# A change to a kernel

A Trainium2 kernel in raw Bass. Each change is traced through the code before it is run; then its result is given, and at the end why.

## The inputs

From the reference program:

~~~python
kernel_name = 'mk_adj_ffn_d1_adj_r2_5cd2df'
~~~

The reference program's inputs, by name, type and shape:

~~~text
x: float32 [8, 1024, 128]
adj: int32 [1024, 1024]
L0_gnn_Wq: float32 [128, 128]
L0_gnn_bq: float32 [128]
L0_gnn_Wk: float32 [128, 128]
L0_gnn_bk: float32 [128]
L0_gnn_Wv: float32 [128, 128]
L0_gnn_bv: float32 [128]
L0_gnn_Wo: float32 [128, 128]
L0_gnn_bo: float32 [128]
L0_gnn_gamma: float32 [128]
L0_gnn_beta: float32 [128]
L0_ffn_Wg: float32 [128, 8]
L0_ffn_bg: float32 [8]
L0_ffn_W1: float32 [8, 128, 256]
L0_ffn_b1: float32 [8, 256]
L0_ffn_W2: float32 [8, 256, 128]
L0_ffn_b2: float32 [8, 128]
~~~

## The kernel

This version passes the check below. Parts that the changes do not touch are left out, as marked.

~~~python
from contextlib import ExitStack
import numpy as np
import concourse.bass as bass
from concourse import mybir
F32 = mybir.dt.float32
BF16 = mybir.dt.bfloat16
I32 = mybir.dt.int32
U32 = mybir.dt.uint32
ALU = mybir.AluOpType
ACT = mybir.ActivationFunctionType
AXIS = mybir.AxisListType
P = 128
BATCH, SEQ, D = 8, 1024, 128
HEADS, DH = 4, 32
EXPERTS, HIDDEN = 8, 256
BLOCK = 512
TILES = BLOCK // P
TOKENS = BATCH * SEQ
BLOCKS = TOKENS // BLOCK
CHUNKS = SEQ // P
STEPS = BLOCKS * CHUNKS
# ... lines 22 to 26 left out
E_RING = 3
PARTS = 12
FIRST = -3
PAIRS = [(a, b) for a in range(EXPERTS) for b in range(a + 1, EXPERTS)]
NP = len(PAIRS)
# ... lines 32 to 34 left out
ID_AT = 2 * D
NOWHERE = 1 << 20
FFN_TILES = (TOKENS + NP * (P - 1)) // P
# ... lines 38 to 41 left out
    return (v + 1) * TILES - NP * (P - 1) // P
GROUPS = [(12, 0, sure(12)), (14, sure(12), sure(14)), (15, sure(14), sure(15)), (15, sure(15), FFN_TILES)]
REST = len(GROUPS) - 1
GROUP_OF = {at: g for g, (_, at, _) in enumerate(GROUPS)}
# ... lines 46 to 52 stand in the diff
def code_of(a, b):
    return float(SPREAD[a] + SPREAD[b])
def need(eng, sem, value):
    if value > 0:
        eng.wait_ge(sem, value)
def is_block(u):
    return 0 <= u < BLOCKS
def done(u):
    return min(max(u + 1, 0), BLOCKS)
def graph_transformer_layer(nc, x, adjT, wqT, bq, wkT, bk, wvT, bv, woT, bo, gamma, beta,
                            wg, bg, w1, b1T, w2, b2, out):
    ctx = ExitStack()
    with ctx:
# ... lines 66 to 80 left out
        one_row = sb("one_row", [1, P])
# ... lines 82 to 90 left out
        W_Q, W_K, W_V, W_O = range(4)
# ... lines 92 to 133 left out
        NG = len(GROUPS)
        n_row = sb("n_row", [1, NG, NP])
        pad_at = sb("pad_at", [1, NP], I32)
        offsets_i = sb("offsets_i", [1, 3, NP], I32)
        offsets_row = sb("offsets_row", [1, 3, NP])
        offsets = sb("offsets", [NP, 3])
        home_i = sb("home_i", [NP, 1], I32)
        home = sb("home", [NP, 1])
        tri_pairs = sb("tri_pairs", [NP, NP])
# ... lines 143 to 146 left out
        n_col, tiles_col, t_col, end_col, begin_col, left_col, fit_col, base_col = (
            sb(name, [NP, NG]) for name in ("n_col", "tiles_col", "t_col", "end_col", "begin_col", "left_col",
# ... lines 149 to 154 left out
        ln = {}
        for n in ("1", "2", "3"):
            ln[n] = dict(stats=sb(f"ln{n}_stats", [P, TILES, 6]), mv=sb(f"ln{n}_mv", [P, TILES, 3]),
                         minus=sb(f"ln{n}_minus", [P, TILES, 1]), var=sb(f"ln{n}_var", [P, TILES, 1]),
                         rstd=sb(f"ln{n}_rstd", [P, TILES, 1]), shift=sb(f"ln{n}_shift", [P, TILES, 1]),
                         s_stats=sem(f"ln{n}_stats_ready"), s_mv=sem(f"ln{n}_mv_ready"),
                         s_minus=sem(f"ln{n}_minus_ready"), s_var=sem(f"ln{n}_var_ready"),
                         s_rstd=sem(f"ln{n}_rstd_ready"), s_shift=sem(f"ln{n}_shift_ready"),
                         s_out=sem(f"ln{n}_out_ready"))
        scores_ps = bank("scores_ps", [P, HEADS, BLOCK])
# ... lines 165 to 170 stand in the diff
        xt_at = [B2_SPAN + k * ROW for k in range(XT_RING)]
        e_flat = e[:].rearrange("p a b c -> p (a b c)")
        xT_at = [k * P for k in range(XN_RING)]
        hid_at = [xT_at[-1] + P + k * 4 * P for k in range(H_RING)]
        o_at = [hid_at[-1] + 4 * P + k * D for k in range(O_RING)]
        wc_at = [k * 2 * WAY_IN for k in range(W_RING)]
        x2b_at = [W_RING * 2 * WAY_IN + k * D for k in range(2)]
# ... lines 178 to 180 left out
        rows_loaded = sem("rows_loaded")
# ... lines 182 to 185 left out
        consts_ready = sem("consts_ready")
# ... lines 187 to 209 left out
        proj_filled = sem("proj_filled")
        xn2T_filled, xn2T_ready = sem("xn2T_filled"), sem("xn2T_ready")
        gate_filled, gate_drained = sem("gate_filled"), sem("gate_drained")
        rank_filled, ranks_ready = sem("rank_filled"), sem("ranks_ready")
# ... lines 214 to 221 left out
        one_hot_ready = sem("one_hot_ready")
# ... lines 223 to 231 left out
        n_col_filled, n_col_ready = sem("n_col_filled"), sem("n_col_ready")
        over_ready, tiles_ready, t_col_ready = sem("over_ready"), sem("tiles_ready"), sem("t_col_ready")
        end_filled, end_ready, begin_ready = sem("end_filled"), sem("end_ready"), sem("begin_ready")
        inside_ready, owner_ready = sem("inside_ready"), sem("owner_ready")
        left_ready, fit_ready, done_ready = sem("left_ready"), sem("fit_ready"), sem("done_ready")
        table_filled, table_ready = sem("table_filled"), sem("table_ready")
# ... lines 238 to 250 left out
        def _(sp):
# ... lines 252 to 270 left out
            for k, b in enumerate((gamma, beta)):
                sp.dma_start(rows[:, k, :], row(b, D)).then_inc(rows_loaded, 16)
            sp.dma_start(wg_in[:], wg).then_inc(rows_loaded, 16)
            sp.dma_start(bg_in[:, 0, :], row(bg, EXPERTS)).then_inc(rows_loaded, 16)
            sp.dma_start(b2_rep[:], b2.rearrange("(a e) d -> a e d", a=1).to_broadcast([P, EXPERTS, D]))\
                .then_inc(rows_loaded, 16)
# ... lines 277 to 296 left out
            sp.wait_ge(q_filled, BLOCKS)
            sp.wait_ge(ctx_ready, STEPS - CHUNKS)
            n_padded = 0
            for i in range(FFN_TILES):
                if i in GROUP_OF:
                    g = GROUP_OF[i]
                    sp.wait_ge(table_ready, g + 1)
                    for k in range(3):
                        sp.wait_ge(scattered[k], 16 * TILES * len(range(k, GROUPS[g][0] + 1, 3)))
# ... lines 306 to 321 left out
        def _(pe):
            def scores(s):
# ... lines 324 to 329 left out
                for h in range(HEADS):
                    rows_of = slice(DH * h, DH * (h + 1))
                    ins = pe.matmul(scores_ps[:, h, :], kT[u // 2 % 2][rows_of, j * P:(j + 1) * P],
                                    qT[u % 3][rows_of, :], start=True, stop=True)
                ins.then_inc(score_ready, 1)
            def context(s):
# ... lines 336 to 340 left out
                for h in range(HEADS):
                    rows_of = slice(DH * h, DH * (h + 1))
                    ins = pe.matmul(ctx_ps[rows_of, :], v_sb[u // 2 % 2][:, j, rows_of], e[:, s % E_RING, h, :],
                                    start=True, stop=True)
                ins.then_inc(ctx_ready, 1)
                if j == 0:
                    need(pe, z_turned, u)
                for h in range(HEADS):
                    rows_of = slice(DH * h, DH * (h + 1))
                    ins = pe.matmul(z_ps[rows_of, :], one_column[:, j, :], e[:, s % E_RING, h, :],
                                    start=j == 0, stop=j == CHUNKS - 1, skip_group_check=True)
                ins.then_inc(z_added, 1)
            def turn_xn(v):
                pe.wait_ge(ln["1"]["s_out"], v + 1)
                need(pe, one_hot_ready, done(v - 5))
                for t in range(TILES):
                    ins = pe.transpose(job_ps[0][:, t * P:(t + 1) * P], xn[:, v % 2, t, :], ident[:])
                ins.then_inc(xnT_filled, 1)
            def keys(v):
                pe.wait_ge(xnT_bo_ready, v + 1)
                pe.matmul(job_ps[0][:], w_proj[:, W_K, :], xnT[:, v % 2, :], start=True, stop=True)\
                    .then_inc(k_filled, 1)
            def values(v):
                pe.wait_ge(k_ready, v + 1)
                for t in range(TILES):
                    cols = slice(t * P, (t + 1) * P)
                    ins = pe.matmul(job_ps[0][:, cols], xnT[:, v % 2, cols], w_proj[:, W_V, :], start=True, stop=True)
                ins.then_inc(v_filled, 1)
            def queries(v):
                pe.wait_ge(v_ready, v + 1)
# ... lines 371 to 376 stand in the diff
                    ins = pe.transpose(job_ps[0][:, t * P:(t + 1) * P], x_rows[:, v % 3, t, 0:D], ident[:])
                ins.then_inc(xn2T_filled, 1)
            def gate(v):
                pe.wait_ge(xn2T_ready, v + 1)
                if v == 0:
                    pe.wait_ge(gates_spread, 1)
                for t in range(TILES):
                    ins = pe.matmul(job_ps[0][:, t * SPAN:(t + 1) * SPAN], xn2T[:, t * P:(t + 1) * P], wg_sb[:],
                                    start=True, stop=True)
                ins.then_inc(gate_filled, 1)
            def rank(v):
                pe.wait_ge(one_hot_ready, v + 1)
                if v == 15:
                    pe.wait_ge(table_ready, 2)
                need(pe, ln["2"]["s_out"], done(v + 1))
                to = job_ps[1][:, 0:(TILES + 1) * NP].rearrange("p (t n) -> p t n", n=NP)
                pe.matmul(to[:, 0:TILES, :], tri[:], one_hot[:], start=True, stop=False, skip_group_check=True)
                pe.matmul(to[:, TILES, :], all_ones[:], one_hot[:, TILES - 1, :], start=False, stop=False,
                          skip_group_check=True)
                for t in range(TILES - 1):
                    pe.matmul(to[:, t + 1:TILES + 1, :], all_ones[:],
                              one_hot[:, t:t + 1, :].to_broadcast([P, TILES - t, NP]),
                              start=False, stop=False, skip_group_check=True)
                if v == 0:
                    pe.wait_ge(ranks_begun, 1)
                before = first_rank[0:1] if v == 0 else totals[:, (v - 1) % 2]
                pe.matmul(to[:], one_row[:], before.to_broadcast([1, TILES + 1, NP]), start=False, stop=True,
                          skip_group_check=True).then_inc(rank_filled, 1)
# ... lines 405 to 412 stand in the diff
                    pe.matmul(job_ps[1][:, cols], ctxT[:, cols], w_proj[:, W_O, :], start=True, stop=False)
                    ins = pe.matmul(job_ps[1][:, cols], xnT_bo[:, v % 4, cols], ident[:], start=False, stop=True)
                ins.then_inc(proj_filled, 1)
# ... lines 416 to 435 stand in the diff
                    ins = pe.matmul(to[:, 1 + k, :], offsets[:, k:k + 1], owner[:, g, 0:n], start=True, stop=True)
                ins.then_inc(table_filled, 1)
            def turn_tile(i):
                r = i % XT_RING
                pe.wait_ge(xt_loaded[r], 16 * (i // XT_RING + 1))
                need(pe, xt_turned, i - 1)
                if i == 0:
                    pe.wait_ge(clipped, STEPS)
                pe.transpose(scores_ps[:, 2 + i % 2, 0:P], near[:, xt_at[r]:xt_at[r] + D], ident[:])\
                    .then_inc(xt_filled, 1)
            def first_product(i):
                pe.wait_ge(xt_turned, i + 1)
                need(pe, hidden_ready, 4 * (i - 1))
                xT = e_flat[:, xT_at[i % XN_RING]:xT_at[i % XN_RING] + P]
                for k in range(4):
# ... lines 451 to 453 left out
                    ins = pe.matmul(scores_ps[:, i % 2, k * P:(k + 1) * P], part_flat[:, at:at + P], xT,
                                    start=True, stop=True)
                ins.then_inc(hidden_pre, 1)
            ways_out = {}
            def load_ways_out(i):
                if i in GROUP_OF:
                    pe.wait_ge(table_ready, GROUP_OF[i] + 1)
                if i == 0:
                    pe.wait_ge(experts_loaded, 16 * 4)
                _, ways_out[i] = nc.values_load_multi_w_load_instructions(
                    table[0:1, i, 1:3], engines=(mybir.EngineType.PE,), min_val=0, max_val=(EXPERTS - 1) * WIDE,
                    skip_runtime_bounds_check_because="a tile has one pair or none, and these are its constants")
            def second_product(i):
                to = (ctx_ps, z_ps)[i % 2][:, 0:D]
                need(pe, o_ready, i - 1)
                if i == 0:
                    pe.wait_ge(ctx_turned, STEPS)
                if i == 1:
                    pe.wait_ge(z_turned, BLOCKS)
                for k in range(4):
                    pe.wait_ge(hidden_ready, 4 * i + k + 1)
                    h_at = hid_at[i % H_RING] + k * P
                    w_out = experts[:, WAY_IN + k % 2 * D:WAY_IN + k % 2 * D + (EXPERTS - 1) * WIDE + D]
                    ins = pe.matmul(to, e_flat[:, h_at:h_at + P], w_out[:, bass.ds(ways_out[i][k // 2], D)],
                                    start=k == 0, stop=k == 3)
                ins.then_inc(y_ready, 1)
            pe.wait_ge(ident_ready, 1)
            pe.wait_ge(proj_loaded, 16 * 8)
            pe.matmul(job_ps[1][:, 0:1], w_proj[:, W_O, :], bv_sb[:], start=True, stop=True).then_inc(bias_filled, 1)
            for u in range(FIRST, BLOCKS + 1):
                for j in range(CHUNKS if u < BLOCKS else LAG):
                    s = u * CHUNKS + j
                    if s == 0:
                        pe.wait_ge(consts_ready, 1)
                    if 0 <= s < STEPS:
# ... lines 489 to 543 stand in the diff
                    load_ways_out(k - 2)
                if 1 <= k <= FFN_TILES:
                    first_product(k - 1)
# ... lines 547 to 549 left out
        def _(act):
            def exponentials(s):
                act.wait_ge(clipped, s + 1)
                every = e[:, s % E_RING]
                nc.scalar.activation(every, every, ACT.Exp, scale=SCORE_SCALE).then_inc(exp_done, 1)
            def normalise(l, v, dst, src):
                act.wait_ge(l["s_shift"], v + 1)
                for t in range(TILES):
                    ins = nc.scalar.activation(dst[:, t, :], src[:, t, :], ACT.Identity, bias=l["shift"][:, t, :],
                                               scale=l["rstd"][:, t, :])
                ins.then_inc(l["s_out"], 1)
            def normalise_x(v):
                need(act, xnT_filled, v - 1)
                normalise(ln["1"], v, xn[:, v % 2], x_in[:, v % 2])
            def normalise_proj(v):
                need(act, x2_ready, v)
                normalise(ln["2"], v, n2, job_ps[1][:].rearrange("p (t d) -> p t d", d=D))
            def normalise_x2(v):
                normalise(ln["3"], v, x_rows[:, v % 3, :, 0:D], x_rows[:, v % 3, :, D:2 * D])
            def drain_xnT(v):
                act.wait_ge(xnT_filled, v + 1)
                nc.scalar.activation(xnT[:, v % 2, :], job_ps[0][:], ACT.Copy)
                need(act, proj_filled, done(v - 4))
# ... lines 573 to 581 left out
            def drain_v(v):
                act.wait_ge(v_filled, v + 1)
                need(act, ctx_ready, CHUNKS * 2 * (v // 2 - 1))
                nc.scalar.activation(v_sb[v // 2 % 2][:, v % 2 * TILES:(v % 2 + 1) * TILES, :],
                                     job_ps[0][:].rearrange("p (t d) -> p t d", d=D), ACT.Copy).then_inc(v_ready, 1)
            def drain_q(v):
                act.wait_ge(q_filled, v + 1)
                need(act, clipped, CHUNKS * (v - 2))
                nc.scalar.activation(qT[v % 3], job_ps[0][:], ACT.Identity, bias=bq_sb[:, 0:1])\
                    .then_inc(q_ready, 1)
            def drain_xn2T(v):
                act.wait_ge(xn2T_filled, v + 1)
                need(act, gate_filled, v)
                nc.scalar.activation(xn2T[:], job_ps[0][:], ACT.Copy).then_inc(xn2T_ready, 1)
            def drain_turned(i):
                act.wait_ge(xt_filled, i + 1)
                need(act, hidden_pre, i - XN_RING + 1)
# ... lines 599 to 601 left out
            def gelus(i):
                need(act, y_ready, i - H_RING + 1)
# ... lines 604 to 610 left out
            act.wait_ge(ident_ready, 1)
            for u in range(FIRST, BLOCKS + 1):
                for j in range(CHUNKS if u < BLOCKS else LAG):
# ... lines 614 to 646 stand in the diff
                if 1 <= k <= FFN_TILES:
                    gelus(k - 1)
        @block.vector
        def _(dve):
            def statistics(l, v, src):
                need(dve, l["s_out"], v)
                for t in range(TILES):
                    ins = dve.bn_stats(l["stats"][:, t, :], src[:, t, :])
                ins.then_inc(l["s_stats"], 1)
                dve.wait_ge(l["s_stats"], v + 1)
                for t in range(TILES):
                    ins = dve.bn_aggr(l["mv"][:, t, 0:2], l["stats"][:, t, :])
                ins.then_inc(l["s_mv"], 1)
                dve.wait_ge(l["s_mv"], v + 1)
                if v == 0:
                    dve.wait_ge(ident_ready, 1)
                dve.tensor_reduce(l["var"][:, :, 0], l["mv"][:, :, 1:3], AXIS.X, ALU.add).then_inc(l["s_var"], 1)
# ... lines 664 to 669 left out
            def clip(s):
# ... lines 671 to 675 left out
                need(dve, z_added, s - E_RING + 1)
                to = bound[:, u % 2, j:j + 1, :].to_broadcast([P, HEADS, BLOCK])
# ... lines 678 to 694 left out
            def scale_last(j):
                at = (CHUNKS * (BLOCKS - 1) + j) % PARTS
                pair = ctx_part[:, at:at + 2]
                dve.wait_ge(z_inverted, BLOCKS)
# ... lines 699 to 701 left out
            def add_last(j):
                v = BLOCKS - 1
                to, at = ctx_sum[:, v % 2], (CHUNKS * v + j) % PARTS
                if j < CHUNKS // 2:
                    dve.wait_ge(ctx_scaled, CHUNKS // 2 * v + j // 2 + 1)
                else:
                    dve.wait_ge(last_scaled, (j - CHUNKS // 2) // 2 + 1)
                if j == 1:
                    need(dve, ctxT_ready, v - 1)
                    first = ctx_part[:, at - 1]
                else:
                    dve.wait_ge(ctx_added, (CHUNKS - 1) * v + j - 1)
                    first = to
                dve.tensor_tensor(to, first, ctx_part[:, at], ALU.add).then_inc(ctx_added, 1)
# ... lines 716 to 719 left out
            def choose(v):
                dve.wait_ge(gate_filled, v + 1)
                if v == 0:
                    dve.wait_ge(gates_spread, 1)
                dve.tensor_tensor(gates[:], job_ps[0][:, 0:TILES * SPAN].rearrange("p (t e) -> p t e", e=SPAN),
                                  bg_row[:].to_broadcast([P, TILES, SPAN]), ALU.add).then_inc(gate_drained, 1)
                dve.wait_ge(gate_drained, v + 1)
                for t in range(TILES):
                    ins = dve.max(best[:, t, :], gates[:, t, :])
                ins.then_inc(best_ready, 1)
                dve.wait_ge(best_ready, v + 1)
                for t in range(TILES):
                    ins = dve.max_index(best_at[:, t, :], best[:, t, :], gates[:, t, :])
                ins.then_inc(best_at_ready, 1)
                dve.wait_ge(best_at_ready, v + 1)
                code = job_ps[0][:, 2 * P:2 * P + TILES].rearrange("p (t a) -> p t a", a=1)
                dve.tensor_reduce(code[:, :, 0], best_at[:, :, 0:2], AXIS.X, ALU.add).then_inc(code_ready, 1)
                dve.wait_ge(code_ready, v + 1)
                need(dve, rank_filled, v)
                dve.tensor_tensor(one_hot[:], code.to_broadcast([P, TILES, NP]),
                                  code_table[:].to_broadcast([P, TILES, NP]), ALU.is_equal).then_inc(one_hot_ready, 1)
            def place(v):
                dve.wait_ge(rank_filled, v + 1)
                ranks = job_ps[1][:, 0:(TILES + 1) * NP].rearrange("p (t n) -> p t n", n=NP)
                dve.tensor_tensor(own_rank[:], ranks[:, 0:TILES, :], one_hot[:], ALU.mult).then_inc(own_rank_ready, 1)
                dve.tensor_copy(totals[:, v % 2, 0, :], ranks[0:1, TILES, :]).then_inc(ranks_ready, 1)
                dve.wait_ge(own_rank_ready, v + 1)
                if v >= 2:
                    dve.wait_ge(scattered[(v - 2) % 3], 16 * TILES * ((v - 2) // 3 + 1))
                with nc.allow_low_precision(reason="a slot is a whole number below 2**24"):
                    dve.tensor_reduce(slot[:, v % 2, :], own_rank[:], AXIS.X, ALU.add).then_inc(slot_ready, 1)
            def sum_biases(a):
                if a == 0:
                    dve.wait_ge(rows_loaded, 16 * 5)
                    dve.wait_ge(clipped, STEPS - CHUNKS)
                    dve.wait_ge(ctx_ready, STEPS - 2 * CHUNKS)
                    dve.wait_ge(ln["1"]["s_out"], BLOCKS)
                at, n = PAIRS.index((a, a + 1)), EXPERTS - 1 - a
                dve.tensor_tensor(b2_pair[:, at * D:(at + n) * D].rearrange("p (n d) -> p n d", d=D),
                                  b2_rep[:, a + 1:EXPERTS, :], b2_rep[:, a:a + 1, :].to_broadcast([P, n, D]),
                                  ALU.add).then_inc(b2_paired, 1)
            def count_rows(g):
                v = GROUPS[g][0]
                last = totals[:, v % 2, 0, :]
                dve.wait_ge(ranks_ready, v + 1)
                if g == REST:
                    dve.tensor_copy(pad_at[:], last).then_inc(pad_at_ready, 1)
                dve.tensor_tensor(n_row[:, g, :], last, first_rank[0:1, 0, :], ALU.subtract).then_inc(n_row_ready, 1)
            def count_tiles(g):
# ... lines 769 to 776 stand in the diff
                dve.wait_ge(over_ready, g + 1)
                dve.tensor_reduce(tiles_col[:, one], over[:, g, :], AXIS.X, ALU.add).then_inc(tiles_ready, 1)
                dve.wait_ge(tiles_ready, g + 1)
                need(dve, done_ready, g)
                dve.tensor_tensor(t_col[:, one], tiles_col[:, one], done_col[:, one], ALU.subtract)\
                    .then_inc(t_col_ready, 1)
# ... lines 783 to 789 stand in the diff
                dve.tensor_scalar(inside[:, g, 0:n], count_f[:, 0:n], end_col[:, one], None, ALU.is_lt)\
                    .then_inc(inside_ready, 1)
                dve.wait_ge(begin_ready, g + 1)
                dve.wait_ge(inside_ready, g + 1)
                dve.scalar_tensor_tensor(out=owner[:, g, 0:n], in0=count_f[:, 0:n], scalar=begin_col[:, one],
                                         in1=inside[:, g, 0:n], op0=ALU.is_ge, op1=ALU.mult)
                dve.scalar_tensor_tensor(out=base_col[:, one], in0=done_col[:, one], scalar=begin_col[:, one],
                                         in1=home[:], op0=ALU.subtract, op1=ALU.add).then_inc(owner_ready, 1)
                if g < REST:
                    dve.tensor_scalar(left_col[:, one], begin_col[:, one], -1.0, float(n), ALU.mult, ALU.add)\
                        .then_inc(left_ready, 1)
                    dve.wait_ge(left_ready, g + 1)
                    dve.scalar_tensor_tensor(out=fit_col[:, one], in0=left_col[:, one], scalar=0.0, in1=t_col[:, one],
                                             op0=ALU.max, op1=ALU.min).then_inc(fit_ready, 1)
                    dve.wait_ge(fit_ready, g + 1)
                    dve.tensor_tensor(done_col[:, g + 1:g + 2], done_col[:, one], fit_col[:, one], ALU.add)\
                        .then_inc(done_ready, 1)
            def write_table(g):
# ... lines 808 to 814 stand in the diff
            offsets_of = {}
            def copy_weights(i):
                if i == 0:
                    dve.wait_ge(clipped, STEPS)
                    dve.wait_ge(experts_loaded, 16 * 4)
                if i in GROUP_OF:
                    dve.wait_ge(table_ready, GROUP_OF[i] + 1)
                _, offsets_of[i] = nc.values_load_multi_w_load_instructions(
                    table[0:1, i, 1:4], engines=(mybir.EngineType.DVE,), min_val=0, max_val=(EXPERTS - 1) * WIDE,
                    skip_runtime_bounds_check_because="a tile has one pair or none, and these are its constants")
                need(dve, y_ready, i - W_RING + 1)
# ... lines 826 to 829 left out
            def add_bias(i):
                x2_at, at = xt_at[i % XT_RING] + D, x2b_at[i % 2]
                dve.wait_ge(xt_filled, i + 1)
                need(dve, o_ready, i - 1)
                if i == 0:
                    dve.wait_ge(b2_paired, EXPERTS - 1)
                dve.tensor_tensor(part_flat[:, at:at + D], near[:, x2_at:x2_at + D],
                                  b2_pair[:, bass.ds(offsets_of[i][2], D)], ALU.add).then_inc(x2b_ready, 1)
            def finish(i):
# ... lines 839 to 843 left out
                dve.tensor_tensor(e_flat[:, at:at + D], (ctx_ps, z_ps)[i % 2][:, 0:D],
                                  part_flat[:, x2b_at[i % 2]:x2b_at[i % 2] + D], ALU.add).then_inc(o_ready, 1)
            for u in range(FIRST, BLOCKS + 1):
                for j in range(CHUNKS if u < BLOCKS else LAG):
# ... lines 848 to 852 left out
                    if 0 <= s - LAG < STEPS:
                        turn(s - LAG)
                    if u == FIRST and j == 0:
# ... lines 856 to 904 stand in the diff
                        add_last(n)
                    turn_sum(15)
# ... lines 907 to 938 stand in the diff
                    add_bias(k - 2)
                    finish(k - 2)
        @block.gpsimd
        def _(pool):
# ... lines 943 to 945 left out
            for n in ("1", "2", "3"):
                nc.gpsimd.memset(ln[n]["mv"][:, :, 2:3], LN_EPS)
            nc.gpsimd.memset(one_row[:], 1.0)
            nc.gpsimd.memset(one_column[:], 0.0)
            nc.gpsimd.memset(tri[:], 1.0)
            nc.gpsimd.memset(tri_pairs[:], 1.0)
# ... lines 952 to 959 left out
            def pool_consts():
# ... lines 961 to 964 left out
                nc.gpsimd.affine_select(out=tri_pairs[:], in_=tri_pairs[:], compare_op=ALU.is_ge, fill=0.0, base=0,
# ... lines 966 to 986 left out
                nc.gpsimd.memset(one_row[:, 0:1], 1.0).then_inc(consts_ready, 1)
# ... lines 988 to 996 left out
            def root(l, v):
                pool.wait_ge(l["s_var"], v + 1)
                need(pool, l["s_out"], v)
                nc.gpsimd.tensor_tensor(l["minus"][:], l["mv"][:, :, 0:1], minus_one[:], ALU.mult)\
                    .then_inc(l["s_minus"], 1)
                nc.gpsimd.tensor_tensor(l["rstd"][:], l["var"][:], minus_half[:], ALU.pow).then_inc(l["s_rstd"], 1)
                pool.wait_ge(l["s_minus"], v + 1)
                pool.wait_ge(l["s_rstd"], v + 1)
                nc.gpsimd.tensor_tensor(l["shift"][:], l["minus"][:], l["rstd"][:], ALU.mult).then_inc(l["s_shift"], 1)
            def scatter(v, tiles=range(TILES)):
                pool.wait_ge(slot_ready, v + 1)
                pool.wait_ge(ln["3"]["s_out"], v + 1)
                pool.wait_ge(id_ready, v + 1)
                for t in tiles:
                    nc.gpsimd.indirect_dma_start(
                        out=sorted_rows, out_offset=bass.IndirectOffsetOnAxis(ap=slot[:, v % 2, t:t + 1], axis=0),
                        in_=x_rows[:, v % 3, t, :], in_offset=None).then_inc(scattered[v % 3], 16)
            def add_residual(v):
                if v >= 3:
                    pool.wait_ge(scattered[v % 3], 16 * TILES * (v // 3))
                nc.gpsimd.iota(x_rows_u[:, v % 3, :, ID_AT:ID_AT + 1], [[P, TILES], [1, 1]], base=v * BLOCK,
                               channel_multiplier=1).then_inc(id_ready, 1)
                pool.wait_ge(ln["2"]["s_out"], v + 1)
                nc.gpsimd.tensor_tensor(n2[:], n2[:], gamma_row, ALU.mult).then_inc(gamma_done, 1)
                pool.wait_ge(gamma_done, v + 1)
                pool.wait_ge(beta_added, v + 1)
                nc.gpsimd.tensor_tensor(x_rows[:, v % 3, :, D:2 * D], n2[:], x_post[:, v % 2], ALU.add)\
                    .then_inc(x2_ready, 1)
# ... lines 1025 to 1027 left out
            def scale(v, j):
                if j == 0:
                    pool.wait_ge(z_inverted, v + 1)
                    pool.wait_ge(ctx_turned, CHUNKS * (v + 1))
                at = (CHUNKS * v + j) % PARTS
                pair = ctx_part[:, at:at + 2]
                nc.gpsimd.tensor_tensor(pair, pair, z_inv[:, v % 2, j:j + 2].to_broadcast([P, 2, SQUARES, DH]),
                                        ALU.mult).then_inc(ctx_scaled, 1)
            def add_context(v, j):
                to, at = ctx_sum[:, v % 2], (CHUNKS * v + j) % PARTS
                pool.wait_ge(ctx_scaled, CHUNKS // 2 * v + j // 2 + 1)
                if j == 1:
                    need(pool, ctxT_ready, v - 1)
                    first = ctx_part[:, at - 1]
                else:
                    pool.wait_ge(ctx_added, (CHUNKS - 1) * v + j - 1)
                    first = to
                nc.gpsimd.tensor_tensor(to, first, ctx_part[:, at], ALU.add).then_inc(ctx_added, 1)
# ... lines 1046 to 1048 left out
            def store(i):
                pool.wait_ge(o_ready, i + 1)
                r = i % XT_RING
                at, id_at = o_at[i % O_RING], xt_at[r] + ID_AT
                nc.gpsimd.indirect_dma_start(
                    out=out_rows, out_offset=bass.IndirectOffsetOnAxis(ap=near_u[:, id_at:id_at + 1], axis=0),
# ... lines 1055 to 1078 stand in the diff
                    pool_consts()
                if u == -1:
                    prepare_bounds()
                    pool.wait_ge(rows_loaded, 16 * 5)
                    for k, at in enumerate(SPREAD):
                        nc.gpsimd.tensor_copy(wg_sb[:, at:at + 1], wg_in[:, k:k + 1])
                        ins = nc.gpsimd.tensor_copy(bg_row[:, :, at:at + 1], bg_in[:, :, k:k + 1])
                    ins.then_inc(gates_spread, 1)
                if is_block(u - 3):
# ... lines 1088 to 1113 stand in the diff
                if 0 <= k - PAD_SLOT < NP - SP_PADS:
                    pad(SP_PADS + k - PAD_SLOT)
                if k >= 2:
                    store(k - 2)
def kernel(x, adj, L0_gnn_Wq, L0_gnn_bq, L0_gnn_Wk, L0_gnn_bk, L0_gnn_Wv, L0_gnn_bv, L0_gnn_Wo, L0_gnn_bo,
# ... lines 1119 to 1132 left out
    out = nc.dram_tensor("out", (BATCH, SEQ, D), F32, kind="ExternalOutput").ap()
# ... lines 1134 to 1136 left out
~~~

## The check

Each version is built for the chip and then run in the instruction-level simulator with its race detector on. The run must end, and the outputs must be finite and agree with the reference within bounds. A version can fail by a data race, a semaphore race, a deadlock, NaN or inf, wrong values, a read of memory that it has not written, or a refusal by the build. The simulator fills memory that was never written with NaN and refuses most reads of bytes that still belong to an earlier tile. The race detector takes semaphore waits and drains, with what follows from them, as order. Queue order serves between TensorE's matmuls and transposes, except in the row-tile case below; on another engine it does not order a compute instruction's write after an earlier compute instruction's read, whatever the distance. It also counts as data races, when nothing orders them, two engines on one PSUM bank and 32-partition quadrant, reads included; two matmuls from different row tiles of one tiling mode into one bank and quadrant; and two Pool instructions in which different Q7 cores both read or both write the same 16 partitions, the cores being counted from each operand's start partition. A wait on an engine's compute instruction covers its earlier compute instructions. Most reads of SBUF or PSUM bytes last written under another tensor's name are refused, padding included.

## Change 1, to the kernel above

~~~diff
--- before.py
+++ after.py
@@ -46,7 +46,7 @@
 LONGEST = max(end - at for _, at, end in GROUPS)
 SLOTS = FFN_TILES + 2
 SP_PADS = 16
-PAD_LOAD, PAD_SLOT = 18, 20
+PAD_LOAD, PAD_SLOT = 19, 21
 SPREAD = [0, 1, 4, 9, 15, 22, 32, 34]
 SPAN = SPREAD[-1] + 1
 LOWEST = -3.0e38
@@ -165,6 +165,7 @@
         ctx_ps = bank("ctx_ps", [P, BLOCK])
         z_ps = bank("z_ps", [P, BLOCK])
         job_ps = [bank(f"job_ps{k}", [P, BLOCK]) for k in range(2)]
+        table_ps = [job_ps[0]] + [job_ps[1]] * (len(GROUPS) - 1)
         experts, part_flat = bound_mem[:, 0, :], bound_mem[:, 1, :]
         B2_SPAN = (EXPERTS - 1) * WIDE + D
         b2_pair = near[:, 0:B2_SPAN]
@@ -371,6 +372,8 @@
                 pe.matmul(job_ps[0][:], w_proj[:, W_Q, :], xnT[:, v % 2, :], start=True, stop=True)\
                     .then_inc(q_filled, 1)
             def turn_xn2(v):
+                if v == 13:
+                    pe.wait_ge(table_ready, 1)
                 pe.wait_ge(ln["3"]["s_out"], v + 1)
                 need(pe, q_ready, done(v + 4))
                 for t in range(TILES):
@@ -405,8 +408,6 @@
             def project(v):
                 pe.wait_ge(ctxT_ready, v + 1)
                 need(pe, ranks_ready, done(v - 2))
-                if v == 14:
-                    pe.wait_ge(table_ready, 1)
                 pe.wait_ge(xnT_bo_ready, v + 1)
                 for t in range(TILES):
                     cols = slice(t * P, (t + 1) * P)
@@ -416,20 +417,22 @@
             def columns(g):
                 pe.wait_ge(n_row_ready, g + 1)
                 need(pe, table_ready, g)
-                ins = pe.matmul(job_ps[1][0:NP, 0:1], n_row[:, g, :], one_row[:, 0:1], start=True, stop=True)
+                if g == 0:
+                    pe.wait_ge(one_hot_ready, 13)
+                ins = pe.matmul(table_ps[g][0:NP, 0:1], n_row[:, g, :], one_row[:, 0:1], start=True, stop=True)
                 if g == 0:
                     for k in range(3):
-                        ins = pe.matmul(job_ps[1][0:NP, 1 + k:2 + k], offsets_row[:, k, :], one_row[:, 0:1],
+                        ins = pe.matmul(table_ps[g][0:NP, 1 + k:2 + k], offsets_row[:, k, :], one_row[:, 0:1],
                                         start=True, stop=True)
                 ins.then_inc(n_col_filled, 1)
             def ends(g):
                 pe.wait_ge(t_col_ready, g + 1)
-                pe.matmul(job_ps[1][0:NP, 8:9], tri_pairs[:], t_col[:, g:g + 1], start=True, stop=True)\
+                pe.matmul(table_ps[g][0:NP, 8:9], tri_pairs[:], t_col[:, g:g + 1], start=True, stop=True)\
                     .then_inc(end_filled, 1)
             def lookup(g):
                 n = GROUPS[g][2] - GROUPS[g][1]
                 pe.wait_ge(owner_ready, g + 1)
-                to = job_ps[1][0:1, 16:16 + 4 * n].rearrange("a (k i) -> a k i", k=4)
+                to = table_ps[g][0:1, 16:16 + 4 * n].rearrange("a (k i) -> a k i", k=4)
                 pe.matmul(to[:, 0, :], base_col[:, g:g + 1], owner[:, g, 0:n], start=True, stop=False)
                 pe.matmul(to[:, 0, :], one_row[:, 0:1], count_f[0:1, 0:n], start=False, stop=True)
                 for k in range(3):
@@ -489,55 +492,57 @@
                         scores(s)
                     if 0 <= s - LAG < STEPS:
                         context(s - LAG)
-                    if j == 0 and is_block(u + 2):
+                    last = u == BLOCKS - 1
+                    if j == 0 and is_block(u - 3):
+                        gate(u - 3)
+                    if j == (2 if last else 1) and is_block(u - 2):
+                        project(u - 2)
+                    if j == 2 and is_block(u + 2):
                         turn_xn(u + 2)
-                    if j == 1 and is_block(u + 2):
+                    if j == 3 and is_block(u + 2):
                         keys(u + 2)
-                    if j == 2 and is_block(u + 2):
+                    if j == 4 and is_block(u + 2):
                         values(u + 2)
-                    if j == 3 and is_block(u + 2):
+                    if j == 5 and is_block(u + 2):
                         queries(u + 2)
-                    if j == (4 if u < BLOCKS - 1 else 2) and is_block(u - 3):
+                    if j == (1 if last else 5) and is_block(u - 3):
                         rank(u - 3)
-                    if u == BLOCKS - 1 and j == 4:
+                    if last and j == 2:
                         columns(0)
-                    if u == BLOCKS - 1 and j == 5:
+                    if last and j == 3:
                         ends(0)
-                    if u == BLOCKS - 1 and j == 6:
+                    if last and j == 4:
                         lookup(0)
-                    if j == 5 and is_block(u - 2):
+                    if j == 7 and is_block(u - 2):
                         turn_xn2(u - 2)
-                    if j == 6 and is_block(u - 2):
-                        gate(u - 2)
-                    if j == 7 and is_block(u - 1):
-                        project(u - 1)
             for k in range(SLOTS):
-                if k == 0:
+                if k == 2:
                     rank(13)
                 if k == 5:
+                    project(15)
+                if k == 6:
                     turn_xn2(14)
-                    project(15)
-                if k == 7:
+                if k == 8:
                     gate(14)
-                if k == 9:
+                if k == 10:
                     rank(14)
-                if k == 11:
+                if k == 12:
                     columns(1)
-                if k == 12:
+                if k == 13:
                     turn_xn2(15)
                     ends(1)
-                if k == 13:
+                if k == 14:
                     lookup(1)
-                if k == 14:
+                if k == 15:
                     gate(15)
-                if k == 16:
+                if k == 17:
                     rank(15)
-                if k in (18, 21):
-                    columns((k - 12) // 3)
                 if k in (19, 22):
-                    ends((k - 13) // 3)
+                    columns((k - 13) // 3)
                 if k in (20, 23):
-                    lookup((k - 14) // 3)
+                    ends((k - 14) // 3)
+                if k in (21, 24):
+                    lookup((k - 15) // 3)
                 if k < FFN_TILES:
                     turn_tile(k)
                 if k >= 2:
@@ -614,33 +619,34 @@
                     s = u * CHUNKS + j
                     if 0 <= s < STEPS:
                         exponentials(s)
-                    if j == 0 and is_block(u + 2):
+                    if j == 2 and is_block(u + 2):
                         drain_xnT(u + 2)
-                    if j == 1 and is_block(u + 2):
+                    if j == 3 and is_block(u + 2):
                         drain_k(u + 2)
-                    if j == 1 and is_block(u - 2):
+                    if j == (4 if u == BLOCKS - 1 else 3) and is_block(u - 2):
                         normalise_proj(u - 2)
-                    if j == 2 and is_block(u + 2):
+                    if j == 4 and is_block(u + 2):
                         drain_v(u + 2)
-                    if j == 3 and is_block(u + 2):
+                    if j == 5 and is_block(u + 2):
                         drain_q(u + 2)
-                    if j == 4 and is_block(u - 2):
+                    if j == 6 and is_block(u - 2):
                         normalise_x2(u - 2)
-                    if j == 5 and is_block(u - 2):
+                    if j == 7 and is_block(u - 2):
                         drain_xn2T(u - 2)
-                    if j == 6 and is_block(u + 3):
+                    if j == 7 and is_block(u + 3):
                         normalise_x(u + 3)
             act.wait_ge(z_added, STEPS)
             for k in range(SLOTS):
-                if k == 4:
+                if k == 1:
+                    normalise_proj(14)
+                if k == 5:
                     normalise_x2(14)
-                if k == 6:
+                if k == 7:
                     drain_xn2T(14)
-                if k == 7:
                     normalise_proj(15)
-                if k == 11:
+                if k == 12:
                     normalise_x2(15)
-                if k == 13:
+                if k == 14:
                     drain_xn2T(15)
                 if k < FFN_TILES:
                     drain_turned(k)
@@ -769,8 +775,8 @@
                 one = slice(g, g + 1)
                 dve.wait_ge(n_col_filled, g + 1)
                 if g == 0:
-                    dve.tensor_copy(offsets[:], job_ps[1][0:NP, 1:4])
-                dve.tensor_copy(n_col[:, one], job_ps[1][0:NP, 0:1]).then_inc(n_col_ready, 1)
+                    dve.tensor_copy(offsets[:], table_ps[g][0:NP, 1:4])
+                dve.tensor_copy(n_col[:, one], table_ps[g][0:NP, 0:1]).then_inc(n_col_ready, 1)
                 dve.wait_ge(n_col_ready, g + 1)
                 kind, less = (1, ALU.is_lt) if g == REST else (0, ALU.is_le)
                 dve.tensor_scalar(over[:, g, :], edge[:, kind, :], n_col[:, one], None, less).then_inc(over_ready, 1)
@@ -783,7 +789,7 @@
             def pick(g):
                 one, n = slice(g, g + 1), GROUPS[g][2] - GROUPS[g][1]
                 dve.wait_ge(end_filled, g + 1)
-                dve.tensor_copy(end_col[:, one], job_ps[1][0:NP, 8:9]).then_inc(end_ready, 1)
+                dve.tensor_copy(end_col[:, one], table_ps[g][0:NP, 8:9]).then_inc(end_ready, 1)
                 dve.wait_ge(end_ready, g + 1)
                 dve.tensor_tensor(begin_col[:, one], end_col[:, one], t_col[:, one], ALU.subtract)\
                     .then_inc(begin_ready, 1)
@@ -808,7 +814,7 @@
                 at, end = GROUPS[g][1:]
                 n = end - at
                 dve.wait_ge(table_filled, g + 1)
-                of = job_ps[1][0:1, 16:16 + 4 * n].rearrange("a (k i) -> a k i", k=4)
+                of = table_ps[g][0:1, 16:16 + 4 * n].rearrange("a (k i) -> a k i", k=4)
                 dve.tensor_scalar(table[:, at:end, 0], of[:, 0, :], float(SPARE), float(SPARE), ALU.add, ALU.min)
                 dve.tensor_copy(table[:, at:end, 1:4].rearrange("a i k -> a k i"), of[:, 1:4, :])\
                     .then_inc(table_ready, 1)
@@ -856,49 +862,53 @@
                         dve.wait_ge(bias_filled, 1)
                         dve.scalar_tensor_tensor(out=bo_all[:], in0=job_ps[1][:, 0:1], scalar=float(CHUNKS),
                                                  in1=bo_sb[:], op0=ALU.mult, op1=ALU.add).then_inc(bias_ready, 1)
-                    if j == 0 and is_block(u - 2):
+                    if j == 0 and is_block(u - 3):
+                        if u == 3:
+                            dve.wait_ge(rows_loaded, 16 * 5)
+                            dve.wait_ge(consts_ready, 1)
+                        choose(u - 3)
+                    if j == (3 if u == BLOCKS - 1 else 2) and is_block(u - 2):
                         dve.wait_ge(proj_filled, u - 1)
                         statistics(ln["2"], u - 2, job_ps[1][:].rearrange("p (t d) -> p t d", d=D))
                     if j == 1 and is_block(u - 1):
                         invert_sums(u - 1)
-                    if j == 2 and is_block(u + 3):
+                    if j == 3 and is_block(u + 3):
                         dve.wait_ge(x_loaded[(u + 3) % 2], 16 * ((u + 3) // 2 + 1))
                         statistics(ln["1"], u + 3, x_in[:, (u + 3) % 2])
-                    if j == 3 and is_block(u - 2):
+                    if j == 5 and is_block(u - 2):
                         dve.wait_ge(x2_ready, u - 1)
                         statistics(ln["3"], u - 2, x_rows[:, (u - 2) % 3, :, D:2 * D])
-                    if j == (5 if u < BLOCKS - 1 else 3) and is_block(u - 3):
+                    if j == (1 if u == BLOCKS - 1 else 6) and is_block(u - 3):
                         place(u - 3)
-                    if j == 6 and is_block(u - 1):
+                    if j == 7 and is_block(u - 1):
                         turn_sum(u - 1)
-                    if j == 7 and is_block(u - 2):
-                        if u == 2:
-                            dve.wait_ge(rows_loaded, 16 * 5)
-                            dve.wait_ge(consts_ready, 1)
-                        choose(u - 2)
                     if u == BLOCKS - 1:
+                        if j == 1:
+                            count_rows(0)
+                        if j == 2:
+                            count_tiles(0)
                         if j == 3:
-                            count_rows(0)
+                            pick(0)
                         if j == 4:
-                            count_tiles(0)
-                        if j == 5:
-                            pick(0)
-                        if j == 6:
                             write_table(0)
-                        for a in {0: (), 1: (0,), 2: (1,), 4: (2, 3), 5: (4, 5, 6)}.get(j, ()):
+                        for a in {2: (0,), 4: (1,), 6: (2, 3), 7: (4, 5, 6)}.get(j, ()):
                             sum_biases(a)
             for k in range(SLOTS):
                 if k == 0:
                     scale_last(4)
                     scale_last(6)
+                if k == 0:
+                    dve.wait_ge(proj_filled, 15)
+                    statistics(ln["2"], 14, job_ps[1][:].rearrange("p (t d) -> p t d", d=D))
                 if k == 1:
-                    place(13)
                     add_last(1)
                 if k == 2:
+                    add_last(2)
+                if k == 3:
+                    place(13)
                     dve.wait_ge(x2_ready, 15)
                     statistics(ln["3"], 14, x_rows[:, 14 % 3, :, D:2 * D])
-                if k == 3:
-                    for n in (2, 3, 4):
+                    for n in (3, 4):
                         add_last(n)
                 if k == 4:
                     for n in (5, 6, 7):
@@ -907,32 +917,32 @@
                 if k == 6:
                     dve.wait_ge(proj_filled, 16)
                     statistics(ln["2"], 15, job_ps[1][:].rearrange("p (t d) -> p t d", d=D))
-                if k == 8:
+                if k == 9:
                     choose(14)
-                if k == 9:
+                if k == 10:
                     dve.wait_ge(x2_ready, 16)
                     statistics(ln["3"], 15, x_rows[:, 15 % 3, :, D:2 * D])
-                if k == 10:
+                if k == 11:
                     place(14)
                     count_rows(1)
-                if k == 11:
+                if k == 12:
                     count_tiles(1)
-                if k == 12:
+                if k == 13:
                     pick(1)
-                if k == 13:
+                if k == 14:
                     write_table(1)
-                if k == 15:
+                if k == 16:
                     choose(15)
-                if k == 17:
+                if k == 18:
                     place(15)
                     count_rows(2)
                     count_rows(3)
-                if k in (18, 21):
-                    count_tiles((k - 12) // 3)
                 if k in (19, 22):
-                    pick((k - 13) // 3)
+                    count_tiles((k - 13) // 3)
                 if k in (20, 23):
-                    write_table((k - 14) // 3)
+                    pick((k - 14) // 3)
+                if k in (21, 24):
+                    write_table((k - 15) // 3)
                 if k < FFN_TILES:
                     copy_weights(k)
                 if k >= 2:
@@ -1055,24 +1065,27 @@
                     in_=e_flat[:, at:at + D], in_offset=None, bounds_check=TOKENS - 1, oob_is_err=False)\
                     .then_inc(out_stored[r], 16)
             for u in range(FIRST, BLOCKS):
-                if is_block(u - 2):
-                    root(ln["2"], u - 2)
                 if is_block(u - 1):
                     scale(u - 1, 0)
                 if is_block(u - 2):
-                    add_residual(u - 2)
+                    root(ln["2"], u - 2)
                 if is_block(u - 1):
                     add_context(u - 1, 1)
                     scale(u - 1, 2)
                     add_context(u - 1, 2)
+                if is_block(u - 2):
+                    add_residual(u - 2)
+                if is_block(u - 1):
                     add_context(u - 1, 3)
+                    scale(u - 1, 4)
+                    add_context(u - 1, 4)
                 if is_block(u - 2):
                     root(ln["3"], u - 2)
                 if is_block(u - 1):
-                    for j in (4, 6):
-                        scale(u - 1, j)
-                        add_context(u - 1, j)
-                        add_context(u - 1, j + 1)
+                    add_context(u - 1, 5)
+                    scale(u - 1, 6)
+                    add_context(u - 1, 6)
+                    add_context(u - 1, 7)
                 if is_block(u + 3):
                     root(ln["1"], u + 3)
                 if u == FIRST:
@@ -1088,26 +1101,26 @@
                     scatter(u - 3)
                 if is_block(u - 1):
                     add_beta(u - 1)
+            scale(15, 0)
             root(ln["2"], 14)
-            scale(15, 0)
+            scale(15, 2)
             add_residual(14)
-            scale(15, 2)
             add_beta(15)
             for k in range(SLOTS):
-                if k == 3:
+                if k == 4:
                     root(ln["3"], 14)
-                if k in (4, 5):
-                    scatter(13, (2 * k - 8, 2 * k - 7))
+                if k in (5, 6):
+                    scatter(13, (2 * k - 10, 2 * k - 9))
                 if k == 7:
                     root(ln["2"], 15)
                 if k == 8:
                     add_residual(15)
-                if k == 10:
+                if k == 11:
                     root(ln["3"], 15)
-                if k in (11, 12):
-                    scatter(14, (2 * k - 22, 2 * k - 21))
-                if k in (18, 19):
-                    scatter(15, (2 * k - 36, 2 * k - 35))
+                if k in (12, 13):
+                    scatter(14, (2 * k - 24, 2 * k - 23))
+                if k in (19, 20):
+                    scatter(15, (2 * k - 38, 2 * k - 37))
                 if k == PAD_SLOT:
                     pool.wait_ge(pad_at_ready, 1)
                     pool.wait_ge(spare_padded, 16)
~~~

### Trace

1. Hunks in order.
- PAD_LOAD and PAD_SLOT move to 19 and 21.
- `table_ps` is a new list: entry 0 is `job_ps[0]`, the rest `job_ps[1]`. No new allocation.
- `turn_xn2(13)` gains the wait on `table_ready` 1; `project(14)` loses it.
- `columns`, `ends`, `lookup` write `table_ps[g]`; `columns(0)` also waits `one_hot_ready` 13.
- PE main loop: gate(u-3) at j 0, project(u-2) at j 1 (j 2 when u = 15), the xn jobs at j 2..5, rank(u-3) at j 5 (j 1 when u = 15), group-0 table work at j 2..4, turn_xn2(u-2) at j 7. The tail slots shift.
- ACT: drains at j 2..5, normalise_proj(u-2) at j 3 (j 4 when u = 15), normalise_x2 at j 6, drain_xn2T and normalise_x at j 7. The tail shifts.
- DVE: `count_tiles`, `pick`, `write_table` read `table_ps[g]`. choose(u-3) at j 0, ln2 statistics at j 2 (j 3 last), ln3 at j 5, place at j 6 (j 1 last), turn_sum at j 7. The tail shifts.
- Pool: roots, scales and context adds reordered; tail slots move.

2. Bank `job_ps[0]` in a middle trip, u = 8. gate(5) waits `xn2T_ready` 6, which is the drain of the transposes made by turn_xn2(5) at u = 7, j 7. choose(5) reads the gates, writes `code` into the same bank and ends in `one_hot_ready` 6. turn_xn(10) at j 2 has `need(pe, one_hot_ready, done(v - 5))` = done(5) = 6. So the transposes land after the last DVE read. turn_xn2(6) at j 7 has `need(pe, q_ready, done(v + 4))` = done(10) = 11, the drain of queries(10) issued at j 5. This bank's rotation is ordered by those two waits.

3. Bank `job_ps[1]` in the same trip. project(6) at j 1 has `need(pe, ranks_ready, done(v - 2))` = done(4) = 5. place(4) ran at u = 7, j 6, and its `ranks_ready` increment follows the `own_rank` read on DVE, so the wait covers both. The ln2 statistics wait `proj_filled` u - 1 = 7, root(6) follows on Pool, and ACT normalises at j 3. rank(5) at j 5 waits `ln["2"]["s_out"]` for done(6) = 7, which is normalise_proj(6). project(6) was queued at j 1, ahead of rank(5), so the chain can run. The first trips agree: at u = 2 project(0) goes out with no rank, and at u = 3 project(1) precedes rank(0), which needs `s_out` 2.

4. Does Pool's new order cut its own chain? At u = 8 it issues scale(7, 0), root(ln2, 6), add_context(7, 1), scale(7, 2), add_context(7, 2), add_residual(6), add_context(7, 3), scale(7, 4) and so on. add_context(7, 3) needs `ctx_scaled` 4·7 + 1 + 1 = 30, the second scale of the block, already issued. add_context(7, 5) needs 31, the third. `ctx_added` is waited one behind itself. root(ln2, 6) waits for `s_var` 7, fed by project(6) at PE j 1. project(6) needs `ctxT_ready` 7 from turn_sum(6) at u = 7, j 7, hence block 6's adds, all from the previous Pool trip. No loop there.

5. Now the last full trip, u = 15, where `last` is true and positions differ. PE order: j 0 gate(12); j 1 `if j == (1 if last else 5) and is_block(u - 3): rank(u - 3)` gives rank(12); j 2 `if j == (2 if last else 1) and is_block(u - 2): project(u - 2)` gives project(13), followed by turn_xn (u + 2 = 17, not a block, skipped) and columns(0). Here rank precedes project, the reverse of step 3. Does rank's wait allow that?

6. `rank` is untouched by the diff: `need(pe, ln["2"]["s_out"], done(v + 1))`. With v = 12, done(13) = min(14, 16) = 14. `ln["2"]["s_out"]` rises by one per `normalise(ln["2"], v, ...)`, so 14 needs normalise_proj(0) to normalise_proj(13). The thirteenth, block 12, belongs to u = 14. The fourteenth is on ACT at u = 15, j 4: `if j == (4 if u == BLOCKS - 1 else 3)`. It waits `s_shift` 14, which Pool's root(ln2, 13) makes after `s_var` 14. DVE makes that in statistics(ln2, 13) at u = 15, j 3, after `dve.wait_ge(proj_filled, u - 1)` = 14. `proj_filled` 14 is the increment of project(13).

7. Is project(13) issued anywhere before rank(12)? Project calls in the loop come only at j 1 of other trips: u = 14 gives project(12), u = 16 gives project(14). So thirteen projects are queued when PE reaches rank(12). PE waits for `s_out` 14 with the counter capped at 13, and the instruction that would lift it stands behind in the same queue. The PE reorder window only pulls weight loads ahead of matmuls, and a sequencer wait blocks what follows, so project(13) cannot slip past. That is a cycle: PE rank(12) → ACT normalise_proj(13) → Pool root(ln2, 13) → DVE statistics(13) → PE project(13), behind rank(12).

8. DVE gives a second stop: at u = 15, j 1, place(12) waits `rank_filled` 13, never raised, ahead of the statistics at j 3. It confirms the stall and does not break it. In the old order the matching wait was harmless, because project(13) sat at u = 14, j 7 and normalise_proj(13) at u = 15, j 1, both before rank(12) at j 2 or later.

9. Remaining places. `columns(0)` writes `job_ps[0]` after `one_hot_ready` 13, the last reader of the gates, and turn_xn2(13) waits `table_ready` 1; q(15) was drained in trip 13. Those operands are PSUM outputs read by DVE, which is legal. rank(13) at k = 2 wants `s_out` 15, from project(14) at u = 16 and normalise_proj(14) at k = 1, provided LAG exceeds 1; its value is left out. Even had the stall not arisen, project(13) waits only `ranks_ready` done(11) = 12, so nothing would hold it until place(12) had read ranks. The stall comes first, since that project is never issued.

10. Weighing. Through u = 14 the printed waits order both job banks, and no earlier race shows. At u = 15, j 1 PE meets a wait whose sole source is queued behind it, on every schedule. The overwrite of ranks by project(13) is unreachable behind it. The forecast is that the run stops in a deadlock at rank(12).

Verdict before the run: it deadlocks (chance of passing: 3 in 100).

### Result

The version deadlocked.

~~~text
DeadlockException: Deadlock detected!
simulate(): machine quiescent with 40 timeline(s) still parked — deadlock:
  core 0 I-12244: parked on SemWait { wait: SyncWait { sync_type: semaphore, id: 167, ant_name: Some("rank_filled"), wait_mode: sem_ge_imm, wait_value: Some(13), wait_reg: None }, receive_overhead_ns: 7 }
  core 0 I-130: parked on SemWait { wait: SyncWait { sync_type: semaphore, id: 171, ant_name: Some("x2_ready"), wait_mode: sem_ge_imm, wait_value: Some(14), wait_reg: None }, receive_overhead_ns: 0 }
  core 0 I-16357: parked on SemWait { wait: SyncWait { sync_type: semaphore, id: 110, ant_name: Some("ln2_var_ready"), wait_mode: sem_ge_imm, wait_value: Some(14), wait_reg: None }, receive_overhead_ns: 8 }
  core 0 I-4242: parked on SemWait { wait: SyncWait { sync_type: semaphore, id: 113, ant_name: Some("ln2_out_ready"), wait_mode: sem_ge_imm, wait_value: Some(14), wait_reg: None }, receive_overhead_ns: 29 }
[cut]
~~~

## Trying a fix

Steps 6 and 7 found it: `ln2_out_ready` 14 is rank(12)'s wait, `ln2_var_ready` 14 Pool's root, `rank_filled` 13 place(12). The list is cut. The repair must make rank(12) wait for 13 and project(13) for `ranks_ready` 13, keeping the new order.

~~~diff
--- before.py
+++ after.py
@@ -392,5 +392,5 @@
                 if v == 15:
                     pe.wait_ge(table_ready, 2)
-                need(pe, ln["2"]["s_out"], done(v + 1))
+                need(pe, ln["2"]["s_out"], done(v if v == GROUPS[0][0] else v + 1))
                 to = job_ps[1][:, 0:(TILES + 1) * NP].rearrange("p (t n) -> p t n", n=NP)
                 pe.matmul(to[:, 0:TILES, :], tri[:], one_hot[:], start=True, stop=False, skip_group_check=True)
@@ -408,5 +408,5 @@
             def project(v):
                 pe.wait_ge(ctxT_ready, v + 1)
-                need(pe, ranks_ready, done(v - 2))
+                need(pe, ranks_ready, done(v - 1 if v == GROUPS[0][0] + 1 else v - 2))
                 pe.wait_ge(xnT_bo_ready, v + 1)
                 for t in range(TILES):
~~~

rank(12) now needs only normalise_proj(12), from trip 14. project(13) waits until place(12) has read the ranks, closing the overwrite that step 9 saw hidden. project(14) loses rank(12)'s cover of normalise_proj(13), but turn_xn2(13), earlier on PE, waits for `ln["3"]["s_out"]` 14, a later ACT increment. The shifted tail counts line up on the printed lines; left-out waits, such as those of turn and turn_sum, remain the risk. Chance of passing: 83 in 100.

The patched version passed the check.

The run confirms that the last trip and the tail complete with both lines patched; neither line was run alone, and the patched version was not run on a chip. The patch cures the fault: `rank(12)` no longer waits for work queued behind it, and `project(13)` waits for the readers of block 12's ranks. The new order stays whole. The forecast left only left-out waits open, and the run met no fault in them.

## Why change 1 failed

PE meets semaphore waits in queue order, so a wait that can be met only through work queued behind it never clears. The passing kernel had the same wait in `rank`, but queued `project(13)` in trip 14, ahead of `rank(12)`. A chip would hang too: the waits form a cycle in the program itself, and the Trainium skill, under "Debugging Trainium Hangs", names unsatisfiable semaphore waits as a cause.

The trace in hindsight. Steps 6 and 7 decided it, and step 8 correctly named the second stop. Step 9 also named a fault hidden behind the stall, the short wait in `project(13)`. The patched version raises that wait to `done(12)` = 13; the hazard alone was not run. Step 9 left `LAG` open because its value is not printed; the patched version's pass settles that the wait of `rank(13)` at k = 2 can be met.

To carry over. When a schedule change swaps two jobs that share a PSUM bank in one special trip, recompute for that trip each job's wait on the other's drain: the one now first must not wait for the one now behind it, and the one now second must be ordered after the first's readers, by its own wait or through others.
